# A change to a kernel

A Trainium2 kernel in raw Bass. Each change is traced through the code before it is run; then its result is given, and at the end why.

## The inputs

From the reference program:

~~~python
kernel_name = 'mk_xattn_ffn_d1_seqx_r8_71bc03'
~~~

The reference program's inputs, by name, type and shape:

~~~text
x: float32 [16, 128, 128]
ctx_1024: float32 [16, 128, 128]
L0_xattn_Wq: float32 [8, 64]
L0_xattn_bq: float32 [64]
L0_xattn_Wk: float32 [8, 64]
L0_xattn_bk: float32 [64]
L0_xattn_Wv: float32 [8, 64]
L0_xattn_bv: float32 [64]
L0_xattn_Wo: float32 [1024, 128]
L0_xattn_bo: float32 [128]
L0_ffn_router_w: float32 [128, 8]
L0_ffn_wv: float32 [8, 128, 512]
L0_ffn_sv: float32 [8, 1, 512]
L0_ffn_w: float32 [8, 128, 512]
L0_ffn_s: float32 [8, 1, 512]
L0_ffn_w1: float32 [8, 512, 128]
L0_ffn_s1: float32 [8, 1, 128]
~~~

## The kernel

This version passes the check below. Parts that the changes do not touch are left out, as marked.

~~~python
from contextlib import ExitStack
import concourse.bass as bass
from concourse import mybir
ALU = mybir.AluOpType
ACT = mybir.ActivationFunctionType
AX_X = mybir.AxisListType.X
F32 = mybir.dt.float32
I32 = mybir.dt.int32
U32 = mybir.dt.uint32
P = 128
NT = 16
G = 4
NG = NT // G
H = 16
HD = 8
DK = 64
E = 8
F = 512
FC = F // P
TOP = 2
ROWW = P + 2
TOKENS = NT * P
REGION = TOKENS + P
TILES = (TOP * TOKENS + E * (P - 1)) // P
SPARE = TOP * G
assert SPARE >= TILES - TOP * TOKENS // P
# ... lines 27 to 32 stand in the diff
EPS = 1e-5
SCALE = DK ** -0.5
def xattn_moe_kernel(nc, x, ctx, Wq, bq, Wk, bk, Wv, bv, Wo, bo, router_w, wv, sv, w, s, w1, s1, out):
    stack = ExitStack()
    with stack:
        def sb(name, shape, dt=F32):
            return stack.enter_context(nc.sbuf_tensor(name, shape, dt))
        def sem(name):
            return stack.enter_context(nc.semaphore(name))
        bank = [stack.enter_context(nc.psum_tensor(f"bank{i}", [P, 512], F32)) for i in range(8)]
        halves = {"at": 256}
        def in_bank7(*shape):
            many = 1
            for n in shape:
                many *= n
            at = slice(halves["at"], halves["at"] + many)
            halves["at"] += many
            assert halves["at"] <= 512
            if len(shape) == 1:
# ... lines 52 to 59 stand in the diff
        ones = sb("ones", [P, P])
        before = sb("before", [P, P])
        head_mask = sb("head_mask", [P, H])
        minus_half = sb("minus_half", [P, NT])
# ... lines 64 to 70 stand in the diff
        q9 = sb("q9", [HD + 1, DK])
# ... lines 72 to 87 left out
        x_sb = sb("x_sb", [P, NT, P])
# ... lines 89 to 92 left out
        rstd = sb("rstd", [P, NT])
        shift = sb("shift", [P, NT])
        vtmp = sb("vtmp", [P, NT])
        xn = sb("xn", [P, 2, P])
        xnT = sb("xnT", [P, G, P])
# ... lines 98 to 107 left out
        mv2 = sb("mv2", [P, NT, 2])
# ... lines 109 to 114 stand in the diff
        dest = sb("dest", [P, NT, TOP])
        gates_of = [sb(f"gates{b}", [P, G, TOP]) for b in range(2)]
# ... lines 117 to 119 left out
        order = sb("order", [P, G, E], U32)
# ... lines 121 to 128 stand in the diff
        n_tiles = sb("n_tiles", [P, E])
# ... lines 130 to 143 left out
        g_sb = sb("g_sb", [P, E * F])
        v_sb = sb("v_sb", [P, E * F])
        g_scale = sb("g_scale", [P, E * F])
        w1_sb = sb("w1_sb", [P, E * F])
        xs = sb("xs", [P, XB, ROWW])
        xsT = sb("xsT", [P, 2, P])
        g_tile = sb("g_tile", [P, 2, F])
        v_tile = sb("v_tile", [P, 2, F])
        yo = sb("yo", [P, XB, P])
        sv_rows = sb("sv_rows", [E * FC, P])
        sv_col = sb("sv_col", [P, E * FC])
# ... lines 155 to 165 left out
        ld_wv, ld_wg, ld_gs, ld_w1, ld_s1 = (sem(n) for n in ("ld_wv", "ld_wg", "ld_gs", "ld_w1", "ld_s1"))
# ... lines 167 to 172 left out
        xn_ready, xnT_psum, xnT_ready = sem("xn_ready"), sem("xnT_psum"), sem("xnT_ready")
        q_psum, qk_ready = sem("q_psum"), sem("qk_ready")
        sT_psum, sT_ready = sem("sT_psum"), sem("sT_ready")
        s_psum, max_ready, s_shifted = sem("s_psum"), sem("max_ready"), sem("s_shifted")
        p_ready, sum_ready, inv_ready, p_normed = (sem(n) for n in ("p_ready", "sum_ready", "inv_ready", "p_normed"))
# ... lines 178 to 184 stand in the diff
        rows_ready, xn2T_psum, xn2T_ready, logits_psum = (
            sem(n) for n in ("rows_ready", "xn2T_psum", "xn2T_ready", "logits_psum"))
        logits_shifted, logits_exp, picked_ready, gates_ready, rank_psum, pos_ready = (
            sem(n) for n in ("logits_shifted", "logits_exp", "picked_ready", "gates_ready", "rank_psum", "pos_ready"))
        route_step = sem("route_step")
        scattered = [sem(f"scattered{g}") for g in range(NG)]
        counts_psum, counts_read, table_step, early_ready, table_ready, spared = (
            sem(n) for n in ("counts_psum", "counts_read", "table_step", "early_ready", "table_ready", "spared"))
        prefilled = [sem(f"prefilled{g}") for g in range(NG)]
        xs_loaded = [sem(f"xs_loaded{b}") for b in range(XB)]
        y_sent = [sem(f"y_sent{b}") for b in range(XB)]
        xsT_psum, xsT_ready, gate_psum, val_psum = (
            sem(n) for n in ("xsT_psum", "xsT_ready", "gate_psum", "val_psum"))
        g_tile_ready, v_tile_ready = sem("g_tile_ready"), sem("v_tile_ready")
        act_ready, hid_ready, y_psum, yo_ready = (sem(n) for n in ("act_ready", "hid_ready", "y_psum", "yo_ready"))
# ... lines 200 to 216 stand in the diff
                return None
            return t, (AHEAD + j - lag) % 2
        def quarter_of(j, lag):
            return (AHEAD + j - lag) % G
        def q_bank(b):
            return bank[1 + 4 * b]
        def group_at(g, j, lag):
            if (AHEAD + j - lag) % G:
# ... lines 225 to 232 stand in the diff
            return not isinstance(t, int) or t >= 2
# ... lines 234 to 238 left out
        def values(eng, t, b, g0, g1):
            many = g1 - g0
            keys = ctx_sb[:, t, :].rearrange("p (g i) -> p g i", g=H)
            return eng.tensor_tensor(pv[:, b, g0:g1, :, :],
                                     probs[:, b, :, g0:g1].rearrange("p h g -> p g h").unsqueeze(3).to_broadcast([P, many, H, HD]),
                                     keys[:, g0:g1, :].unsqueeze(2).to_broadcast([P, many, H, HD]), ALU.mult)
# ... lines 245 to 270 left out
        with nc.Block() as block:
# ... lines 272 to 332 left out
            def _(pool):
                last_row, last_dest = pool.to_reg(ROWS - 1), pool.to_reg(TOP * TOKENS - 1)
                steps = [0]
                def built(ins):
                    steps[0] += 1
                    ins.then_inc(pool_set, 1)
                    pool.wait_ge(pool_set, steps[0])
                built(pool.memset(ident[:, :], 0.0))
                built(pool.affine_select(out=ident[:, :], in_=ident[:, :], compare_op=ALU.not_equal, fill=1.0,
                                         base=0, pattern=[[-1, P]], channel_multiplier=1))
                built(pool.memset(head_mask[:, :], SCALE))
                built(pool.affine_select(out=head_mask[:, :], in_=head_mask[:, :], compare_op=ALU.is_ge, fill=0.0,
                                         base=0, pattern=[[-HD, H]], channel_multiplier=1))
                built(pool.affine_select(out=head_mask[:, :], in_=head_mask[:, :], compare_op=ALU.is_ge, fill=0.0,
# ... lines 347 to 363 stand in the diff
                built(pool.memset(pad_rows[:, :, :], 0.0))
                built(pool.iota(pad_rows[:, :, P].bitcast(I32), pattern=[[0, G]], base=NOWHERE, channel_multiplier=0))
# ... lines 366 to 369 left out
                for g in range(NG):
# ... lines 371 to 381 left out
                    pool.tensor_tensor(shift[:, at], ones[:, at], vtmp[:, at], ALU.subtract).then_inc(ln1_shift, 1)
                def second_rstd(n, first=0, end=G, done=None):
                    done = n + 1 if done is None else done
                    at, of = slice(n * G + first, n * G + end), slice(first, end)
                    pool.wait_ge(mv2_ready, n * G + end)
# ... lines 387 to 393 stand in the diff
                def step(g, j):
                    if a := group_at(g, j, NORM):
                        second_rstd(a[0])
                    a = tile_at(g, j, 1)
                    if a and a[0] < NT - 1:
# ... lines 399 to 401 left out
                        pool.wait_ge(p_normed, t + 1)
# ... lines 403 to 420 stand in the diff
                        pool.wait_ge(rows_ready, (n + 2) * TOP)
                        pool.wait_ge(meta_ready, (n + 1) * 2)
                        pool.wait_ge(pos_ready, n + 2)
                    rows, pos = rows_of[last_group(n)], pos_of[last_group(n)]
                    for m in range(first, end):
                        if n >= EARLY_G and m and m % 2 == 0:
                            pool.wait_ge(scattered[n], 16 * m)
                        pool.indirect_dma_start(
                            out=routed[:, :],
                            out_offset=bass.IndirectOffsetOnAxis(ap=pos[:, m % TOP, m // TOP:m // TOP + 1], axis=0),
                            in_=rows[:, m // TOP, m % TOP, :], in_offset=None,
# ... lines 432 to 440 stand in the diff
                scatters(NG - 2, 1, G * TOP)
                scatters(NG - 1, 0, G * TOP)
# ... lines 443 to 452 left out
            def _(act):
# ... lines 454 to 463 left out
                def turn(g):
                    at = slice(g * G, g * G + G)
                    act.wait_ge(ld_ctx[g], 16)
                    nc.scalar.copy(ctx_ig[:, at, :, :],
                                   ctx_sb[:, at, :].rearrange("p t (h i) -> p t i h", h=H)).then_inc(ctx_turned, 1)
# ... lines 469 to 484 stand in the diff
                        if first_on(t):
                            act.wait_ge(s_psum, t)
# ... lines 487 to 517 stand in the diff
                        gates_in(a[0])
                def z_turned(t):
                    act.wait_ge(zT_psum, t + 1)
                    if second_on(t):
                        act.wait_ge(o_psum, t - 1)
# ... lines 523 to 529 stand in the diff
                    nc.scalar.copy(rows[:, :, :, P + 1], gates[:, :, :]).then_inc(meta_ready, 1)
# ... lines 531 to 544 left out
                def turned(n):
                    act.wait_ge(xn2T_psum, n + 2)
                    act.wait_ge(logits_psum, n + 1)
                    nc.scalar.copy(xn2T[:, :, :].rearrange("p t n -> p (t n)"), bank[6][:, :]).then_inc(xn2T_ready, 1)
                def rows_but_gates(n):
# ... lines 550 to 554 left out
                    for k in range(TOP):
                        nc.scalar.copy(rows[:, :, k, 0:P], xn2[:, :, :]).then_inc(rows_ready, 1)
                    nc.scalar.copy(rows_i[:, :, :, P], dest[:, bass.ds(n * G, G), :]).then_inc(meta_ready, 1)
# ... lines 558 to 573 stand in the diff
                def gelu(t, c):
                    act.wait_ge(gate_psum, t + 1)
                    if second_on(t):
                        act.wait_ge(hid_ready, t - 1)
                    nc.scalar.activation(act_sb[:, c % 2, :], bank[1 + c % 2][:, :],
# ... lines 579 to 624 stand in the diff
            @block.tensor
            def _(pe):
                pe.sem_inc(logits_psum, 1)
                pe.sem_inc(xn2T_psum, 1)
# ... lines 629 to 637 stand in the diff
                nc.tensor.transpose(bank[0][0:DK, 0:HD + 1], q9[:, :], ident[0:HD + 1, 0:HD + 1])
                nc.tensor.transpose(bank[0][0:DK, 16:17 + HD], k9[:, :], ident[0:HD + 1, 0:HD + 1])
                nc.tensor.transpose(bank[0][:, 32:33 + HD], v9[:, :], ident[0:HD + 1, 0:HD + 1]).then_inc(setup_pe, 1)
# ... lines 641 to 656 left out
                def value_turned():
                    pe.wait_ge(setup_dve, 4)
                    nc.tensor.transpose(bank[7][:, 0:P], o_projT[:, :], ident[:, :])
# ... lines 660 to 665 stand in the diff
                        if second_on(t):
                            pe.wait_ge(qk_ready, t - 1)
                        elif t == 0:
                            pe.wait_ge(setup_dve, 3)
# ... lines 670 to 687 stand in the diff
                            pe.wait_ge(sT_ready, t)
                        pe.wait_ge(qk_ready, t + 1)
                        for c in range(2):
                            part = bank[2][:, c * P:(c + 1) * P]
                            for i in range(HD):
# ... lines 693 to 702 stand in the diff
                                         q_proj[:, HD, :].unsqueeze(2).to_broadcast([P, H, H]), start=True, stop=False)
# ... lines 704 to 709 left out
                    if a := tile_at(g, j, 0):
                        t, b = a
                        pe.wait_ge(sT_ready, t + 1)
                        for c in range(2):
# ... lines 714 to 733 stand in the diff
                        mm = nc.tensor.matmul(bank[4][:, 0:P], pv[:, t % 2, key, :, :].rearrange("p h i -> p (h i)"), ident[:, :],
                                              start=(key == 0), stop=(key == H - 1), is_transpose=True)
                    mm.then_inc(zT_psum, 1)
                def output_sum(t):
                    pe.wait_ge(zT_ready, t + 1)
                    o = bank[4][:, P:2 * P]
                    nc.tensor.matmul(o, zT[:, t % 2, :], o_proj[:, :], start=True, stop=False)
                    nc.tensor.matmul(o, ones[0:HD + 1, :], out_bias[:, :], start=False, stop=False)
                    nc.tensor.matmul(o, ident[:, :], x_sb[:, t, :], start=False, stop=True).then_inc(o_psum, 1)
                def second_turn(n):
                    pe.wait_ge(xn2T_ready, n + 1)
                    for m in range(G):
                        pe.wait_ge(xn2_ready, n * G + (m + 1))
                        mm = nc.tensor.transpose(bank[6][:, m * P:m * P + P], xn2[:, m, :], ident[:, :])
                    mm.then_inc(xn2T_psum, 1)
# ... lines 749 to 756 left out
                    mm.then_inc(logits_psum, 1)
# ... lines 758 to 773 stand in the diff
                        pe.wait_ge(early_ready if t == 0 else table_ready, 1)
                    return pe.value_load(w_off[0:1, bass.ds(t, 1)], min_val=0, max_val=(E - 1) * F)
                def turn_rows(t, c, r):
                    pe.wait_ge(xs_loaded[c % XB], uses(r, c) * 16)
                    if first_on(t):
                        pe.wait_ge(xsT_ready, t)
                    nc.tensor.transpose(bank[0][:, 0:P], xs[:, c % XB, 0:P], ident[:, :]).then_inc(xsT_psum, 1)
# ... lines 781 to 812 left out
                def ffn(i, k):
# ... lines 814 to 817 left out
                    if a := ffn_tile(i, k, 0, (0,)):
# ... lines 819 to 828 stand in the diff
                products(0, 0)
# ... lines 830 to 850 left out
            def _(dve):
                v = nc.vector
                chain = [0]
                def small(ins):
                    chain[0] += 1
                    ins.then_inc(setup_step, 1)
# ... lines 857 to 863 stand in the diff
                    dve.wait_ge(ld_x[g], 16)
                    for t in range(g * G, g * G + G):
                        v.bn_stats(stats[:, t, :], x_sb[:, t, :]).then_inc(ln1_stats, 1)
# ... lines 867 to 896 left out
                def output_projection():
                    dve.wait_ge(setup_pe, 4)
                    v.tensor_copy(out_bias[0:HD, :], bank[7][0:HD, P:2 * P])
# ... lines 900 to 906 stand in the diff
                        if isinstance(t, int) and t in (0, G):
# ... lines 908 to 917 left out
                    if a := tile_at(g, j, 1):
# ... lines 919 to 923 left out
                        if a[0] == 1:
# ... lines 925 to 932 stand in the diff
                        positions(a[0])
# ... lines 934 to 936 left out
                def maximum(t):
                    b = t % 2
                    dve.wait_ge(s_psum, t + 1)
                    scores = bank[3][:, 0:H * H].rearrange("p (h g) -> p h g", h=H)
                    v.tensor_reduce(neg_max[:, b, :], scores, AX_X, ALU.max, negate=True).then_inc(max_ready, 1)
                    dve.wait_ge(max_ready, t + 1)
                    if second_on(t):
                        dve.wait_ge(p_ready, t - 1)
                    v.tensor_tensor(shifted[:, b, :, :], scores,
                                    neg_max[:, b, :].unsqueeze(2).to_broadcast([P, H, H]), ALU.add).then_inc(s_shifted, 1)
                def value_share(t, first=POOL_KEYS):
                    dve.wait_ge(p_normed, t + 1)
                    if second_on(t):
                        dve.wait_ge(zT_psum, t - 1)
                    values(v, t, t % 2, first, H).then_inc(pv_dve, 1)
                def normalise(t):
# ... lines 953 to 958 left out
                    v.tensor_tensor(probs[:, b, :, :], probs[:, b, :, :],
                                    rowinv[:, b, :].unsqueeze(2).to_broadcast([P, H, H]), ALU.mult).then_inc(p_normed, 1)
# ... lines 961 to 967 stand in the diff
                    return x.unsqueeze(2).to_broadcast
                def choices(n):
                    logits = bank[7][:, 0:G * E].rearrange("p (t e) -> p t e", t=G)
                    dve.wait_ge(logits_psum, n + 2)
                    v.memset(pause_dve[:, 1:2], 0.0)
                    for m in range(G):
                        v.max(top8[:, m, :], logits[:, m, :]).then_inc(route_step, 1)
                    dve.wait_ge(route_step, n * CHAIN + 4)
                    v.tensor_copy(best, top8[:, :, 0]).then_inc(route_step, 1)
                    v.tensor_tensor(r2[:, :, 0:E], logits, wide(top8[:, :, 0])([P, G, E]), ALU.subtract)
                    dve.wait_ge(route_step, n * CHAIN + 5)
                    v.tensor_tensor(r2[:, :, E:], top8[:, :, 0:TOP], wide(best)([P, G, TOP]),
                                    ALU.subtract).then_inc(logits_shifted, 1)
                    for m in range(G):
                        v.max_index(order[:, m, :], top8[:, m, :], logits[:, m, :]).then_inc(route_step, 1)
                    dve.wait_ge(route_step, n * CHAIN + 9)
                    v.tensor_tensor(pick[:, :, :, :], expert_col.unsqueeze(1).to_broadcast([P, TOP, G, E]),
# ... lines 985 to 991 stand in the diff
                    if not last_group(n) and n:
                        dve.wait_ge(scattered[n - 1], SENT)
                    dve.wait_ge(rank_psum, n + 1)
# ... lines 995 to 1012 stand in the diff
                def table(ins):
# ... lines 1014 to 1057 left out
                def late_rows():
# ... lines 1059 to 1071 stand in the diff
                    if second_on(t):
                        dve.wait_ge(y_psum, t - 1)
                    v.tensor_tensor(hid[:, c % 2, :], bank[3 + c % 2][:, :], act_sb[:, c % 2, :],
                                    ALU.mult).then_inc(hid_ready, 1)
                def gated(t, c):
# ... lines 1077 to 1080 left out
                    v.scalar_tensor_tensor(yo[:, c % XB, :], y_bank(t, c)[:, 0:P], xs[:, c % XB, P + 1:P + 2],
# ... lines 1082 to 1122 stand in the diff
                gated(4, 4)
# ... lines 1124 to 1156 left out
~~~

## The check

Each version is built for the chip and then run in the instruction-level simulator with its race detector on. The run must end, and the outputs must be finite and agree with the reference within bounds. A version can fail by a data race, a semaphore race, a deadlock, NaN or inf, wrong values, a read of memory that it has not written, or a refusal by the build. The simulator fills memory that was never written with NaN and refuses most reads of bytes that still belong to an earlier tile.

## Change 1, to the kernel above

~~~diff
--- before.py
+++ after.py
@@ -27,6 +27,7 @@
 EARLY_G = NG // 2
 EARLY = -(-(TOP * TOKENS * EARLY_G // NG - E * (P - 1)) // P)
 LEFT = TILES - EARLY
+assert REGION % P == 0
 ROWS = E * REGION + SPARE * P
 NOWHERE = 1 << 20
 XB = 12
@@ -52,8 +53,7 @@
                 return bank[7][:, at]
             return bank[7][:, at].rearrange("p (a b) -> p a b", a=shape[0])
         expert_col, best = in_bank7(G, E), in_bank7(G)
-        r_sum, r_inv = in_bank7(G), in_bank7(G)
-        group_sum, slot, place = in_bank7(E), in_bank7(G, E), in_bank7(TOP, G)
+        r_sum, r_inv, place = in_bank7(G), in_bank7(G), in_bank7(TOP, G)
         routed = nc.dram_tensor("routed", [ROWS, ROWW], F32, kind="Internal").ap()
         expert_out = nc.dram_tensor("expert_out", [TOP * TOKENS, P], F32, kind="Internal").ap()
         ident = sb("ident", [P, P])
@@ -64,7 +64,6 @@
         eps = sb("eps", [P, NT])
         pause_dve, pause_act = sb("pause_dve", [P, 2]), sb("pause_act", [P, 1])
         expert_no = sb("expert_no", [P, G, E])
-        region0 = sb("region0", [P, G, E])
         tile_edges = sb("tile_edges", [P, E, NT])
         tile_no = sb("tile_no", [P, TILES, E])
         pad_rows = sb("pad_rows", [P, G, ROWW])
@@ -109,6 +108,9 @@
         vtmp2 = sb("vtmp2", [P, G])
         centre2 = sb("centre2", [P, G])
         minus_one = sb("minus_one", [P, G])
+        root_p = sb("root_p", [P, G])
+        sum2 = sb("sum2", [P, NT])
+        squares = sb("squares", [P, 2, P])
         rstd2 = sb("rstd2", [P, G])
         shift2 = sb("shift2", [P, G])
         rows_of = [sb(f"rows{b}", [P, G, TOP, ROWW]) for b in range(2)]
@@ -121,8 +123,7 @@
         r2 = sb("r2", [P, G, E + TOP])
         r3 = sb("r3", [P, G, E + TOP])
         pick = sb("pick", [P, TOP, G, E])
-        picked = sb("picked", [P, G, E])
-        carry = sb("carry", [P, E])
+        picked_of = [sb(f"picked{b}", [P, G + 1, E]) for b in range(2)]
         slot_of = sb("slot_of", [P, TOP, G, E])
         pos_of = [sb(f"pos{b}", [P, TOP, G], I32) for b in range(2)]
         over = sb("over", [P, E, NT])
@@ -178,7 +179,8 @@
         pv_pool, pv_dve = sem("pv_pool"), sem("pv_dve")
         zT_psum, zT_ready, o_psum, x2_ready = (sem(n) for n in ("zT_psum", "zT_ready", "o_psum", "x2_ready"))
         sv_ready = sem("sv_ready")
-        st2_ready, w1_scaled, g_scaled = sem("st2_ready"), sem("w1_scaled"), sem("g_scaled")
+        st2_ready, w1_scaled = sem("st2_ready"), sem("w1_scaled")
+        mean2_ready = sem("mean2_ready")
         mv2_ready, eps2_ready, rstd2_ready, centre2_ready, shift2_ready = (
             sem(n) for n in ("mv2_ready", "eps2_ready", "rstd2_ready", "centre2_ready", "shift2_ready"))
         xn2_ready, carry_ready, meta_ready = sem("xn2_ready"), sem("carry_ready"), sem("meta_ready")
@@ -200,17 +202,14 @@
         CHUNKS = [(0, 4), (4, 4), (8, 4), (12, 3), (15, 1)]
         got_rows = [sem(f"got_rows{n}") for n in range(len(CHUNKS))]
         pair_sum, fin_ready, stored = sem("pair_sum"), sem("fin_ready"), sem("stored")
-        POOL_SET, EPS_SET = 17, 8
-        SHARE = E * FC // (G * (NG - 2))
+        POOL_SET, EPS_SET = 18, 9
+        SHARE, SHARE_FROM = 3, 2
         AHEAD = 2
         POOL_KEYS = 11
         NORM, LOGITS, PLACES = 6, 7, 8
         EARLY_TABLE = EARLY_G * G + 3
-        LAST_POOL_KEYS = 6
-        def sends(n):
-            return {9: 3, 10: 6, 11: G * TOP} if n < EARLY_G - 1 else {8: 2, 9: 5, 10: G * TOP}
-        GATES_SCALED = (0, 0, 0, 0, 2, 1, 1, 2, 2)
-        assert sum(GATES_SCALED) == E
+        ACT_STATS = NT - G
+        SENDS = {8: 3, 9: 5, 10: G * TOP}
         def tile_at(g, j, lag):
             t = g * G + (AHEAD + j - lag)
             if isinstance(t, int) and not 0 <= t < NT:
@@ -225,8 +224,10 @@
                 return None
             n = g + (AHEAD + j - lag) // G
             return None if isinstance(n, int) and not 0 <= n < NG else (n,)
-        def inner(g):
-            return 1 <= g < NG - 1
+        def picked_at(n):
+            return picked_of[n % 2][:, 0:G, :]
+        def carry_at(n):
+            return picked_of[n % 2][:, G, :]
         def last_group(n):
             return isinstance(n, int) and n == NG - 1
         def second_on(t):
@@ -347,17 +348,18 @@
                                          base=HD - 1, pattern=[[HD, H]], channel_multiplier=-1))
                 built(pool.memset(minus_half[:, :], -0.5))
                 built(pool.memset(minus_one[:, :], -1.0))
+                built(pool.memset(root_p[:, :], float(P) ** 0.5))
                 built(pool.memset(eps[:, :], EPS))
                 built(pool.memset(ones[:, :], 1.0))
                 built(pool.affine_select(out=before[:, :], in_=ones[:, :], compare_op=ALU.is_ge, fill=0.0,
                                          base=-1, pattern=[[1, P]], channel_multiplier=-1))
                 built(pool.iota(expert_no[:, :, :], pattern=[[0, G], [1, E]], base=0, channel_multiplier=0,
                                 allow_small_or_imprecise_dtypes=True))
-                built(pool.iota(region0[:, :, :], pattern=[[0, G], [REGION, E]], base=0, channel_multiplier=0,
+                built(pool.iota(carry_at(0), pattern=[[REGION // P, E]], base=0, channel_multiplier=0,
                                 allow_small_or_imprecise_dtypes=True))
                 built(pool.iota(dest[:, :, :], pattern=[[TOP * P, NT], [1, TOP]], base=0, channel_multiplier=TOP,
                                 allow_small_or_imprecise_dtypes=True))
-                built(pool.iota(tile_edges[:, :, :], pattern=[[0, E], [P, NT]], base=0, channel_multiplier=0,
+                built(pool.iota(tile_edges[:, :, :], pattern=[[REGION, E], [P, NT]], base=0, channel_multiplier=0,
                                 allow_small_or_imprecise_dtypes=True))
                 built(pool.iota(tile_no[:, :, :], pattern=[[1, TILES], [0, E]], base=0, channel_multiplier=0,
                                 allow_small_or_imprecise_dtypes=True))
@@ -387,7 +389,7 @@
                     pool.tensor_tensor(vtmp2[:, of], mv2[:, at, 1], eps[:, of], ALU.add).then_inc(eps2_ready, 1)
                     pool.wait_ge(eps2_ready, done)
                     pool.tensor_tensor(rstd2[:, of], vtmp2[:, of], minus_half[:, of], ALU.pow).then_inc(rstd2_ready, 1)
-                    pool.tensor_tensor(centre2[:, of], mv2[:, at, 0], minus_one[:, of], ALU.mult).then_inc(centre2_ready, 1)
+                    pool.tensor_tensor(centre2[:, of], mv2[:, at, 0], (minus_one if n == NG - 1 else root_p)[:, of], ALU.mult).then_inc(centre2_ready, 1)
                     pool.wait_ge(rstd2_ready, done)
                     pool.wait_ge(centre2_ready, done)
                     pool.tensor_tensor(shift2[:, of], centre2[:, of], rstd2[:, of], ALU.mult).then_inc(shift2_ready, 1)
@@ -403,18 +405,10 @@
                         if second_on(t):
                             pool.wait_ge(zT_psum, t - 1)
                         values(pool, t, b, 0, POOL_KEYS).then_inc(pv_pool, 1)
-                    first, last = (sum(GATES_SCALED[n] for n in range(len(GATES_SCALED)) if n < AHEAD + G * g + j + d) for d in (0, 1))
-                    for c in range(first, last):
-                        cols = slice(c * F, c * F + F)
-                        if c == 0:
-                            pool.wait_ge(ld_wg, 16)
-                            pool.wait_ge(ld_gs, 16)
-                        pool.tensor_tensor(g_sb[:, cols], g_sb[:, cols], g_scale[:, cols], ALU.mult).then_inc(g_scaled, 1)
                     for lag in range(PLACES, PLACES + G):
                         if a := group_at(g, j, lag):
-                            to_send = sends(a[0])
-                            if lag in to_send:
-                                scatters(a[0], to_send.get(lag - 1, 0), to_send[lag])
+                            if lag in SENDS:
+                                scatters(a[0], SENDS.get(lag - 1, 0), SENDS[lag])
                 def scatters(n, first, end):
                     if first == 0:
                         pool.wait_ge(prefilled[n], 16)
@@ -432,9 +426,6 @@
                             bounds_check=last_row).then_inc(scattered[n], 16)
                 for t in STEADY:
                     step(t // G, t % G)
-                pool.wait_ge(p_normed, NT)
-                pool.wait_ge(zT_psum, NT - 2)
-                values(pool, NT - 1, (NT - 1) % 2, 0, LAST_POOL_KEYS).then_inc(pv_pool, 1)
                 scatters(NG - 2, 0, 1)
                 second_rstd(NG - 1, 0, G - 1, NG)
                 second_rstd(NG - 1, G - 1, G, NG + 1)
@@ -469,16 +460,40 @@
                 def load_gelu():
                     nc.scalar.activation(pause_act[:, :], eps[:, 0:1], ACT.Gelu_apprx_tanh)
                 def step(g, j):
+                    now = g * G + j
+                    if a := tile_at(g, j, 3):
+                        residual(a[0])
                     if a := tile_at(g, j, -2):
                         t, b = a
-                        if isinstance(t, int) and t % G == 0:
+                        if t % G == 0:
                             act.wait_ge(ln1_shift, t // G + 1)
                         if second_on(t):
                             act.wait_ge(xnT_psum, t - 1)
-                        nc.scalar.activation(xn[:, b, :], x_sb[:, t, :], ACT.Identity, scale=rstd[:, bass.ds(t, 1)],
-                                             bias=shift[:, bass.ds(t, 1)]).then_inc(xn_ready, 1)
+                        nc.scalar.activation(xn[:, b, :], x_sb[:, t, :], ACT.Identity, scale=rstd[:, t:t + 1],
+                                             bias=shift[:, t:t + 1]).then_inc(xn_ready, 1)
+                    if a := tile_at(g, j, 3):
+                        second_mean(a[0])
+                    if now == SHARE_FROM:
+                        act.wait_ge(ld_w1, 16)
+                        act.wait_ge(sv_ready, 1)
+                    first = max(now - SHARE_FROM, 0) * SHARE
+                    for c in range(first, min(first + SHARE, E * FC) if now >= SHARE_FROM else 0):
+                        chunk = w1_sb[:, c * P:c * P + P]
+                        nc.scalar.activation(chunk, chunk, ACT.Copy, scale=sv_col[:, c:c + 1]).then_inc(w1_scaled, 1)
+                    if a := tile_at(g, j, 3):
+                        second_squares(a[0])
+                    if a := group_at(g, j, PLACES):
+                        logits_exponentials(a[0])
                     if a := tile_at(g, j, 1):
                         exponentials(a[0])
+                    if a := tile_at(g, j, -2):
+                        t, b = a
+                        act.wait_ge(xnT_psum, t + 1)
+                        if t >= G:
+                            act.wait_ge(s_psum, t - (G - 1))
+                        nc.scalar.copy(xnT[:, quarter_of(j, -2), :], bank[0][:, 0:P]).then_inc(xnT_ready, 1)
+                    if a := group_at(g, j, LOGITS):
+                        turned(a[0])
                     if a := tile_at(g, j, 0):
                         t, b = a
                         act.wait_ge(sT_psum, t + 1)
@@ -487,31 +502,12 @@
                         nc.scalar.copy(scoresT[:, :, :].rearrange("p c t -> p (c t)"),
                                        bank[2][:, 0:2 * P]).then_inc(sT_ready, 1)
                     for n, turns in enumerate(((-1, 0), (-1, 3), (0, 0), (0, 1))):
-                        if isinstance(g, int) and (g, j) == turns:
+                        if (g, j) == turns:
                             turn(n)
-                    if a := group_at(g, j, LOGITS):
-                        turned(a[0])
-                    if a := group_at(g, j, PLACES):
-                        logits_exponentials(a[0])
-                    if inner(g):
-                        share = (g - 1) * (G * SHARE) + j * SHARE
-                        for c in range(SHARE):
-                            chunk = w1_sb[:, bass.ds((share + c) * P, P)]
-                            nc.scalar.activation(chunk, chunk, ACT.Copy, scale=sv_col[:, bass.ds(share + c, 1)]).then_inc(w1_scaled, 1)
-                    elif (g, j) == (0, G - 1):
-                        act.wait_ge(ld_w1, 16)
-                        act.wait_ge(sv_ready, 1)
-                    if a := tile_at(g, j, -2):
-                        t, b = a
-                        act.wait_ge(xnT_psum, t + 1)
-                        if not isinstance(t, int) or t >= G:
-                            act.wait_ge(s_psum, t - (G - 1))
-                        nc.scalar.copy(xnT[:, quarter_of(j, -2), :], bank[0][:, 0:P]).then_inc(xnT_ready, 1)
                     if a := group_at(g, j, PLACES):
                         rows_but_gates(a[0])
                     if a := tile_at(g, j, 2):
                         z_turned(a[0])
-                        residual(a[0])
                     if a := group_at(g, j, NORM):
                         normed(a[0])
                     if a := group_at(g, j, PLACES):
@@ -523,7 +519,21 @@
                     nc.scalar.copy(zT[:, t % 2, :], bank[4][:, 0:P]).then_inc(zT_ready, 1)
                 def residual(t):
                     act.wait_ge(o_psum, t + 1)
-                    nc.scalar.copy(x_sb[:, t, :], bank[4][:, P:2 * P]).then_inc(x2_ready, 1)
+                    if t >= ACT_STATS:
+                        nc.scalar.copy(x_sb[:, t, :], bank[4][:, P:2 * P]).then_inc(x2_ready, 1)
+                    else:
+                        nc.scalar.activation(x_sb[:, t, :], bank[4][:, P:2 * P], ACT.Copy,
+                                             accum_out=sum2[:, t:t + 1]).then_inc(x2_ready, 1)
+                def second_mean(t):
+                    if t < ACT_STATS:
+                        act.wait_ge(x2_ready, t + 1)
+                        nc.scalar.activation(mv2[:, t, 0:1], sum2[:, t:t + 1], ACT.Copy,
+                                             scale=-float(P) ** -1.5).then_inc(mean2_ready, 1)
+                def second_squares(t):
+                    if t < ACT_STATS:
+                        act.wait_ge(mean2_ready, t + 1)
+                        nc.scalar.activation(squares[:, t % 2, :], x_sb[:, t, :], ACT.Square, scale=float(P) ** -0.5,
+                                             bias=mv2[:, t, 0:1], accum_out=mv2[:, t, 1:2]).then_inc(mv2_ready, 1)
                 def gates_in(n):
                     rows, gates = rows_of[last_group(n)], gates_of[last_group(n)]
                     act.wait_ge(gates_ready, n + 1)
@@ -558,16 +568,16 @@
                 def logits_exponentials(n):
                     act.wait_ge(logits_shifted, n + 1)
                     nc.scalar.activation(r3[:, :, :], r2[:, :, :], ACT.Exp).then_inc(logits_exp, 1)
-                def gate_weights(t, c):
+                def value_weights(t, c):
                     if isinstance(t, int) and t == 0:
                         act.wait_ge(early_ready, 1)
-                        act.wait_ge(g_scaled, E)
+                        act.wait_ge(ld_wv, 16)
                     if isinstance(t, int) and t == EARLY:
                         act.wait_ge(table_ready, 1)
                     at = act.value_load(w_off[0:1, bass.ds(t, 1)], min_val=0, max_val=(E - 1) * F)
                     if second_on(t):
                         act.wait_ge(val_psum, t - 1)
-                    nc.scalar.copy(g_tile[:, c % 2, :], g_sb[:, bass.ds(at, F)]).then_inc(g_tile_ready, 1)
+                    nc.scalar.copy(v_tile[:, c % 2, :], v_sb[:, bass.ds(at, F)]).then_inc(v_tile_ready, 1)
                 def rows_turned(t, c):
                     act.wait_ge(xsT_psum, t + 1)
                     nc.scalar.copy(xsT[:, c % 2, :], bank[0][:, 0:P]).then_inc(xsT_ready, 1)
@@ -579,46 +589,47 @@
                                          ACT.Gelu_apprx_tanh).then_inc(act_ready, 1)
                 def ffn(i, k):
                     if a := ffn_tile(i, k, 2, (2,)):
-                        gate_weights(*a[:2])
+                        value_weights(*a[:2])
                         rows_turned(*a[:2])
                     if a := ffn_tile(i, k, 1, (1,)):
                         gelu(*a[:2])
                 for t in STEADY:
                     step(t // G, t % G)
+                logits_exponentials(NG - 2)
+                residual(NT - 3)
                 exponentials(NT - 1)
-                logits_exponentials(NG - 2)
-                gate_weights(0, 0)
+                value_weights(0, 0)
                 z_turned(NT - 2)
                 rows_but_gates(NG - 2)
                 residual(NT - 2)
                 rows_turned(0, 0)
                 load_gelu()
+                z_turned(NT - 1)
                 gates_in(NG - 2)
-                z_turned(NT - 1)
-                gate_weights(1, 1)
+                value_weights(1, 1)
                 residual(NT - 1)
                 rows_turned(1, 1)
                 gelu(0, 0)
                 normed(NG - 1, 0, G - 1, NG)
                 normed(NG - 1, G - 1, G, NG + 1)
-                gate_weights(2, 2)
+                value_weights(2, 2)
                 gelu(1, 1)
                 rows_turned(2, 2)
                 turned(NG - 1)
-                gate_weights(3, 3)
+                value_weights(3, 3)
                 rows_turned(3, 3)
                 rows_but_gates(NG - 1)
                 logits_exponentials(NG - 1)
                 load_gelu()
                 gelu(2, 2)
                 gates_in(NG - 1)
-                gate_weights(4, 4)
+                value_weights(4, 4)
                 rows_turned(4, 4)
                 gelu(3, 3)
-                gate_weights(5, 5)
+                value_weights(5, 5)
                 rows_turned(5, 5)
                 gelu(4, 4)
-                gate_weights(6, 6)
+                value_weights(6, 6)
                 rows_turned(6, 6)
                 gelu(5, 5)
                 ffn_steps(act, ffn, 4)
@@ -629,9 +640,6 @@
                 def keep_warm(many):
                     for _ in range(many):
                         nc.tensor.matmul(bank[7][:, 0:P], ident[:, :], ident[:, :], start=True, stop=True)
-                def fill(many):
-                    for _ in range(many):
-                        nc.tensor.matmul(bank[0][:, P:2 * P], ident[:, :], ident[:, :], start=True, stop=True)
                 pe.wait_ge(pool_set, 2)
                 keep_warm(9)
                 pe.wait_ge(ld_small, 16 * len(SMALL))
@@ -660,6 +668,8 @@
                     nc.tensor.transpose(bank[7][0:HD, P:2 * P], out_biasT[:, :], ident[:, :]).then_inc(setup_pe, 1)
                 def step(g, j):
                     t_now = g * G + j
+                    if a := tile_at(g, j, 3):
+                        output_sum(a[0])
                     if a := tile_at(g, j, -1):
                         t, b = a
                         pe.wait_ge(xnT_ready, t + 1)
@@ -670,18 +680,20 @@
                         nc.tensor.matmul(q_bank(b)[:, 0:P], xnT[:, quarter_of(j, -1), :],
                                          q_proj[:, 0:HD, :].rearrange("p i h -> p (i h)"),
                                          start=True, stop=True).then_inc(q_psum, 1)
-                    if isinstance(g, int) and (g, j) == (-1, AHEAD):
+                    if (g, j) == (-1, AHEAD):
                         value_product()
                     if a := tile_at(g, j, -2):
                         t, b = a
-                        if t >= G:
-                            fill(1)
                         pe.wait_ge(xn_ready, t + 1)
                         if first_on(t):
                             pe.wait_ge(xnT_ready, t)
                         nc.tensor.transpose(bank[0][:, 0:P], xn[:, b, :], ident[:, :]).then_inc(xnT_psum, 1)
-                        if isinstance(t, int) and t < 2:
+                        if t < 2:
                             keep_warm(2)
+                    if a := group_at(g, j, LOGITS):
+                        second_turn(a[0])
+                    if t_now == EARLY_TABLE:
+                        counts(EARLY_G)
                     if a := tile_at(g, j, 0):
                         t, b = a
                         if first_on(t):
@@ -693,10 +705,6 @@
                                 mm = nc.tensor.matmul(part, qk[:, b, i, c * P:(c + 1) * P], ident[:, :],
                                                       start=(i == 0), stop=(i == HD - 1), is_transpose=True)
                         mm.then_inc(sT_psum, 1)
-                    if a := group_at(g, j, LOGITS):
-                        second_turn(a[0])
-                    if a := tile_at(g, j, 0):
-                        t, b = a
                         if first_on(t):
                             pe.wait_ge(s_shifted, t)
                         nc.tensor.matmul(bank[3][:, 0:H * H], xnT[:, quarter_of(j, 0), :],
@@ -714,20 +722,17 @@
                             mm = nc.tensor.matmul(bank[3][:, c * P:(c + 1) * P], scoresT[:, c, :], ident[:, :],
                                                   start=False, stop=(c == 1), is_transpose=True)
                         mm.then_inc(s_psum, 1)
-                    if a := tile_at(g, j, 2):
-                        output_sum(a[0])
-                    if t_now == EARLY_TABLE:
-                        counts(EARLY_G)
-                    if isinstance(g, int) and (g, j) == (-1, 3):
+                    if (g, j) == (-1, 3):
                         value_turned()
-                    if isinstance(g, int) and (g, j) == (0, G - 1):
+                    if (g, j) == (0, G - 1):
                         pe.wait_ge(ld_router, 16)
                 def value_sum(t):
                     if not first_on(t):
                         pe.wait_ge(sv_ready, 1)
                         pe.wait_ge(ld_bo, 16)
                     pe.wait_ge(pv_dve, t + 1)
-                    pe.wait_ge(pv_pool, t + 1)
+                    if t < NT - 1:
+                        pe.wait_ge(pv_pool, t + 1)
                     if first_on(t):
                         pe.wait_ge(x2_ready, t)
                     for key in range(H):
@@ -758,16 +763,16 @@
                 def places(n):
                     pe.wait_ge(picked_ready, n + 1)
                     rank = bank[7][:, 64:64 + G * E]
-                    flat = picked[:, :, :].rearrange("p t e -> p (t e)")
+                    flat = picked_at(n).rearrange("p t e -> p (t e)")
                     nc.tensor.matmul(rank, before[:, :], flat, start=True, stop=False)
                     for m in range(1, G):
                         nc.tensor.matmul(rank[:, m * E:], ones[:, :], flat[:, 0:(G - m) * E], start=False, stop=False)
-                    nc.tensor.matmul(rank, ones[:, :], carry[:, :].unsqueeze(1).to_broadcast([P, G, E]),
+                    nc.tensor.matmul(rank, ones[:, :], carry_at(n).unsqueeze(1).to_broadcast([P, G, E]),
                                      start=False, stop=True).then_inc(rank_psum, 1)
                 def counts(groups):
                     pe.wait_ge(carry_ready, groups)
                     pe.wait_ge(pos_ready, groups + 1)
-                    nc.tensor.matmul(bank[7][:, 128:128 + E], ones[:, :], carry[:, :], start=True, stop=True).then_inc(counts_psum, 1)
+                    nc.tensor.matmul(bank[7][:, 128:128 + E], ones[:, :], carry_at(groups), start=True, stop=True).then_inc(counts_psum, 1)
                 found = {}
                 def weights_of(t):
                     if isinstance(t, int) and t in (0, EARLY):
@@ -819,10 +824,11 @@
                         down(*a[:2])
                 for t in STEADY:
                     step(t // G, t % G)
+                output_sum(NT - 3)
+                places(NG - 2)
                 value_sum(NT - 2)
-                places(NG - 2)
+                turn_rows(0, 0, 0)
                 output_sum(NT - 2)
-                turn_rows(0, 0, 0)
                 value_sum(NT - 1)
                 turn_rows(1, 1, 0)
                 output_sum(NT - 1)
@@ -857,7 +863,6 @@
                     dve.wait_ge(setup_step, chain[0])
                 dve.sem_inc(pos_ready, 1)
                 small(v.memset(wv2[:, :], 0.0))
-                small(v.memset(carry[:, :], 0.0))
                 small(v.memset(early_end[:, 0:1], 0.0))
                 small(v.memset(early[:, E:], 0.0))
                 def statistics(g):
@@ -900,7 +905,7 @@
                     v.tensor_copy(expert_col, expert_no[:, :, :])
                     v.tensor_copy(o_proj[:, :], bank[7][:, 0:P])
                     v.tensor_copy(sv_col[:, :], bank[6][:, 0:E * FC]).then_inc(sv_ready, 1)
-                CHAIN = 14
+                CHAIN = 13
                 def step(g, j):
                     if a := tile_at(g, j, 0):
                         t, b = a
@@ -925,8 +930,6 @@
                             output_projection()
                     if a := tile_at(g, j, 2):
                         value_share(a[0])
-                    if a := tile_at(g, j, 3):
-                        second_statistics(a[0])
                     if a := tile_at(g, j, 1):
                         normalise(a[0])
                     if a := group_at(g, j, PLACES):
@@ -961,7 +964,7 @@
                 def second_statistics(t):
                     dve.wait_ge(x2_ready, t + 1)
                     v.bn_stats(stats2[:, t % G, :], x_sb[:, t, :]).then_inc(st2_ready, 1)
-                    dve.wait_ge(st2_ready, t + 1)
+                    dve.wait_ge(st2_ready, t - ACT_STATS + 1)
                     v.memset(pause_dve[:, 0:1], 0.0)
                     v.bn_aggr(mv2[:, t, :], stats2[:, t % G, :]).then_inc(mv2_ready, 1)
                 def wide(x):
@@ -985,7 +988,7 @@
                                     order[:, :, 0:TOP].rearrange("p t k -> p k t").unsqueeze(3).to_broadcast([P, TOP, G, E]),
                                     ALU.is_equal).then_inc(route_step, 1)
                     dve.wait_ge(route_step, n * CHAIN + 10)
-                    v.tensor_reduce(picked[:, :, :].rearrange("p t e -> p (t e)"),
+                    v.tensor_reduce(picked_at(n).rearrange("p t e -> p (t e)"),
                                     pick[:, :, :, :].rearrange("p k t e -> p (t e) k"), AX_X, ALU.add).then_inc(picked_ready, 1)
                 def positions(n):
                     gates, pos = gates_of[last_group(n)], pos_of[last_group(n)]
@@ -995,18 +998,16 @@
                     dve.wait_ge(logits_exp, n + 1)
                     v.tensor_reduce(r_sum, r3[:, :, 0:E], AX_X, ALU.add)
                     dve.wait_ge(picked_ready, n + 1)
-                    v.tensor_reduce(group_sum, picked[:, :, :].rearrange("p t e -> p e t"), AX_X, ALU.add)
+                    v.tensor_reduce(carry_at(n + 1), picked_of[n % 2][:, :, :].rearrange("p t e -> p e t"),
+                                    AX_X, ALU.add).then_inc(carry_ready, 1)
                     rank = bank[7][:, 64:64 + G * E].rearrange("p (t e) -> p t e", t=G)
-                    v.tensor_tensor(slot, rank, region0[:, :, :], ALU.add).then_inc(route_step, 1)
-                    dve.wait_ge(route_step, n * CHAIN + 11)
                     v.tensor_tensor(slot_of[:, :, :, :], pick[:, :, :, :],
-                                    slot.unsqueeze(1).to_broadcast([P, TOP, G, E]), ALU.mult).then_inc(route_step, 1)
+                                    rank.unsqueeze(1).to_broadcast([P, TOP, G, E]), ALU.mult).then_inc(route_step, 1)
                     v.reciprocal(r_inv, r_sum).then_inc(route_step, 1)
-                    v.tensor_tensor(carry[:, :], carry[:, :], group_sum, ALU.add).then_inc(carry_ready, 1)
-                    dve.wait_ge(route_step, n * CHAIN + 13)
+                    dve.wait_ge(route_step, n * CHAIN + 12)
                     v.tensor_reduce(place, slot_of[:, :, :, :], AX_X, ALU.add).then_inc(route_step, 1)
                     v.tensor_tensor(gates[:, :, :], r3[:, :, E:], wide(r_inv)([P, G, TOP]), ALU.mult).then_inc(gates_ready, 1)
-                    dve.wait_ge(route_step, n * CHAIN + 14)
+                    dve.wait_ge(route_step, n * CHAIN + 13)
                     v.tensor_copy(pos[:, :, :], place).then_inc(pos_ready, 1)
                     dve.wait_ge(carry_ready, n + 1)
                 tab = [0]
@@ -1059,13 +1060,15 @@
                     jumps_of(late, LEFT)
                     v.scalar_tensor_tensor(row_off[:, late], left_no[:, :], float(P), tile_row[:, late],
                                            ALU.mult, ALU.add).then_inc(table_ready, 1)
-                def value_weights(t, c):
+                def gate_weights(t, c):
                     if isinstance(t, int) and t == 0:
-                        dve.wait_ge(ld_wv, 16)
+                        dve.wait_ge(ld_wg, 16)
+                        dve.wait_ge(ld_gs, 16)
                     at = dve.value_load(w_off[0:1, bass.ds(t, 1)], min_val=0, max_val=(E - 1) * F)
                     if second_on(t):
-                        dve.wait_ge(val_psum, t - 1)
-                    v.tensor_copy(v_tile[:, c % 2, :], v_sb[:, bass.ds(at, F)]).then_inc(v_tile_ready, 1)
+                        dve.wait_ge(gate_psum, t - 1)
+                    v.tensor_tensor(g_tile[:, c % 2, :], g_sb[:, bass.ds(at, F)], g_scale[:, bass.ds(at, F)],
+                                    ALU.mult).then_inc(g_tile_ready, 1)
                 def hidden(t, c):
                     dve.wait_ge(val_psum, t + 1)
                     dve.wait_ge(act_ready, t + 1)
@@ -1082,41 +1085,42 @@
                                            s1_sb[:, bass.ds(off, P)], ALU.mult, ALU.mult).then_inc(yo_ready, 1)
                 def ffn(i, k):
                     if a := ffn_tile(i, k, 2, (2,)):
-                        value_weights(*a[:2])
+                        gate_weights(*a[:2])
                     if a := ffn_tile(i, k, 1, (1,)):
                         hidden(*a[:2])
                     if a := ffn_tile(i, k, 0, (0,)):
                         gated(*a[:2])
                 for t in STEADY:
                     step(t // G, t % G)
+                choices(NG - 2)
+                maximum(NT - 1)
                 value_share(NT - 2)
-                value_weights(0, 0)
-                maximum(NT - 1)
-                choices(NG - 2)
                 normalise(NT - 1)
-                value_share(NT - 1, LAST_POOL_KEYS)
+                gate_weights(0, 0)
+                value_share(NT - 1, 0)
                 positions(NG - 2)
+                second_statistics(NT - 4)
                 second_statistics(NT - 3)
                 second_statistics(NT - 2)
-                value_weights(1, 1)
+                gate_weights(1, 1)
                 second_statistics(NT - 1)
                 hidden(0, 0)
-                value_weights(2, 2)
+                gate_weights(2, 2)
                 left_table()
                 hidden(1, 1)
-                value_weights(3, 3)
+                gate_weights(3, 3)
                 gated(0, 0)
                 choices(NG - 1)
                 hidden(2, 2)
-                value_weights(4, 4)
+                gate_weights(4, 4)
                 positions(NG - 1)
                 gated(1, 1)
                 hidden(3, 3)
-                value_weights(5, 5)
+                gate_weights(5, 5)
                 gated(2, 2)
                 late_tiles()
                 hidden(4, 4)
-                value_weights(6, 6)
+                gate_weights(6, 6)
                 gated(3, 3)
                 experts_of(late, LEFT)
                 hidden(5, 5)
~~~

### Trace

1. Hunks in order.
 - Constants: an assert on `REGION % P`; `group_sum` and `slot` leave bank 7, `place` moves.
 - SBUF: `region0`, `picked` and `carry` go; `root_p`, `sum2`, `squares` and `picked_of` (two of [P, G+1, E]) come.
 - Semaphores: `g_scaled` out, `mean2_ready` in. `POOL_SET` 18, `EPS_SET` 9, `SHARE` 3 from step 2, `ACT_STATS` 12, one `SENDS` table.
 - Pool: `root_p` memset, carry iota, `tile_edges` stepped by REGION, `centre2` factor, gate scaling removed, last Pool key share removed.
 - ACT: step reordered; `residual` gains an accumulator; `second_mean` and `second_squares` added; `value_weights` replaces `gate_weights`.
 - PE: `fill` removed; `output_sum` at lag 3; `second_turn` and `counts` earlier; `places` and `counts` read `picked_of`.
 - DVE: `CHAIN` 13, steady `second_statistics` removed, `positions` shortened, `gate_weights` multiplies, tail reordered.

2. Setup count. Built instructions: ident 2, head_mask 3, minus_half, minus_one, root_p (8), eps (9), ones, before, expert_no, carry, dest, tile_edges, tile_no, pad memset, pad iota = 18. Both constants agree.

3. Carry arithmetic. REGION is 2176 = 17·128. The iota puts 17e on every partition, and the matmul with `ones` sums 128 of them to 2176e, which replaces `region0`. `positions(n)` reduces all five rows of `picked_of[n % 2]` into `carry_at(n + 1)`, in the other buffer. `counts` then returns the count plus 2176e, and `tile_edges` carries the same offset. The remaining table lines are left out.

4. Can `choices(n)` overwrite `picked_of[n % 2]` too early? Its readers are `places(n-2)`, which `positions(n-2)` awaits by `rank_psum`, and the carry reduction, awaited by `dve.wait_ge(carry_ready, n + 1)`. `counts(2)` reads buffer 0 row G; the next write there is in `positions(3)`, behind `rank_psum` 4, and PE issued `counts(2)` long before. PE matmuls complete in program order, so this closes.

5. New second-norm statistics. `sum2` is written with `x2_ready`. `second_mean` waits for `x2_ready` t+1 and writes −sum·P^−1.5, which is −mean/√P. `second_squares` waits for `mean2_ready` and sums (x/√P − mean/√P)², the variance. Pool multiplies column 0 by √P for groups 0 to 2 and by −1 for group 3, whose tiles 12 to 15 come from `bn_aggr`. Values agree.

6. Is `mv2_ready` now a race between ACT and DVE? ACT gives 12 increments and DVE 4. DVE's first follows `x2_ready` 13, made by `residual(12)` at step 13, after `second_squares(11)` at step 12 on ACT's strict FIFO. The thirteenth increment cannot overtake the twelfth. Closed.

7. Bank 4. The tail shows the steady loop ending at step 13. At step s, PE does `output_sum(s-1)`, which needs `zT_ready` s, given by `z_turned(s-1)` at ACT step s−1. ACT's `residual(s-1)` follows, and `value_sum(s)` waits for `x2_ready` s. Reads and writes of bank 4 alternate. In the tail `value_sum(15)` waits for `x2_ready` 15 from `residual(14)`, already earlier in ACT's order. No cycle shows.

8. Weights. From step 2, three chunks a step reach 32 at step 12. `g_tile` is rewritten behind `gate_psum` t−1 and `v_tile` behind `val_psum` t−1, matching readers two tiles back. `gate_weights` waits for `ld_wg` and `ld_gs`. The last tile's Pool keys are covered by `value_share(NT - 1, 0)`, with the `pv_pool` wait skipped for t = 15.

9. `positions`, counted for n = 0. `choices` leaves `route_step` at 10. Then `slot_of` makes 11, `reciprocal` 12, `place` 13. The waits are 12 and 13, so `CHAIN` is right. `slot_of` takes one PSUM input, `rank`, and one SBUF input, `pick`, which is legal.

10. What orders `r_sum`? `v.tensor_reduce(r_sum, r3[:, :, 0:E], AX_X, ALU.add)` has no increment. `dve.wait_ge(picked_ready, n + 1)` follows, but that semaphore was raised in `choices(n)`, before `r_sum` was issued. Next come the carry reduction (raising `carry_ready`, not yet awaited), `slot_of`, and `v.reciprocal(r_inv, r_sum)`. The first wait on anything issued after the reduction is `route_step` n·CHAIN+12, and that stands behind the reciprocal.

11. Did the old code order this pair? There `slot` raised `route_step` to 11 and `dve.wait_ge(route_step, n * CHAIN + 11)` stood before `reciprocal`. Completion of `slot` implied completion of the earlier `r_sum`. The change deletes both, so that edge is gone for each of the four groups.

12. Does Vector queue order suffice? The Trainium skill's Vector engine page says the drain does not make a same-engine read-after-write safe. It also reports that one intervening Vector instruction removed the stale read on the chip, and here there are two. That measurement argues for right values, but is not a semaphore order. The kernel awaits a producer even with an instruction between: `place` is awaited at 13 although the `gates` product stands before the copy. A detector that wants a semaphore would report bank 7's `r_sum` bytes.

13. Other bank 7 traffic. `counts(2)` waits for `pos_ready` 3, and the copy of `place` is DVE's last bank 7 access in `positions(1)`. `places(2)` waits for `picked_ready` 3, after `choices(2)` has finished there. Both close.

14. Scatters. At lags 8, 9 and 10, groups 0 and 1 go out at steps 6 to 8 and 10 to 12. They wait for rows, meta and positions made in the same or earlier steps, and none of those producers waits on a later Pool step. Group 2 stays in the tail.

15. Weighing. Counts, values and the printed cross-engine orders hold. The one lost edge is the write of `r_sum` to its read by `reciprocal`, first met in `positions(0)` on every schedule. The forecast is a data race there. The doubt is whether the detector accepts Vector queue order across two intervening instructions.

Verdict before the run: it fails with a data race (chance of passing: 36 in 100).

### Result

The version failed with a data race.

~~~text
RaceCondition: Single-core race (core 0)
READ(bank7) without proper synchronization with prior op WRITE(bank7) which is DVE instruction #121, but this READ is only synchronized with DVE instructions through #119.
Prior Instruction I-4690 : DVE TensorReduce wait:S[logits_exp]>=1 out=[dt.float32@bank7_set+292:[[512, 128], [1, 4]]] in=[dt.float32@r3_set:[[40, 128], [10, 4], [1, 8]]] op=AluOpType.add axis=AxisListType.X 
Current Instruction I-4694 : DVE Reciprocal out=[dt.float32@bank7_set+296:[[512, 128], [1, 4]]] in=[dt.float32@bank7_set+292:[[512, 128], [1, 4]]]  update:S[route_step]++1
~~~

## Trying a fix

Step 10 found it: prior #121 is the bank7+292 reduction into `r_sum`, and I-4694 is `reciprocal`, synchronised only through #119. A repair needs a completion wait covering `r_sum`. `carry_ready` n+1, raised by the next-issued reduction, supplies it without changing `CHAIN`.

~~~diff
--- before.py
+++ after.py
@@ -1004,4 +1004,5 @@
                     v.tensor_tensor(slot_of[:, :, :, :], pick[:, :, :, :],
                                     rank.unsqueeze(1).to_broadcast([P, TOP, G, E]), ALU.mult).then_inc(route_step, 1)
+                    dve.wait_ge(carry_ready, n + 1)
                     v.reciprocal(r_inv, r_sum).then_inc(route_step, 1)
                     dve.wait_ge(route_step, n * CHAIN + 12)
~~~

The carry reduction is issued after `r_sum` on Vector, so its completion covers that write before `reciprocal` reads it. Its increment is issued before the new wait, so no deadlock arises there, and no count or space changes. `r_inv`, `slot_of` and `place` remain covered by the waits at 12 and 13. The remaining risk is a fault later than `positions(0)` that this race hid, in the later groups, the table code or the reordered tail. Chance of passing: 77 in 100.

The patched version passed the check.

The pass confirms that a completion wait between the write of `r_sum` and `reciprocal` removes the race, and that no later fault had been hidden from this check; the patched version was not run on a chip. The patch cures the fault. The closing `carry_ready` wait in `positions` is now redundant but harmless.

## Why change 1 failed

The deciding rule is the one the race message applies: Vector queue order does not synchronise a write with a later read. It takes a wait that proves the write complete, such as one that counts an increment made by the write or by a Vector compute instruction issued after it, or an explicit drain between the two. Before the change, the increment of the `slot` sum and the wait for it protected `r_sum`.

The Trainium skill's Vector engine page agrees that the drain does not make such a read safe, but measured that one intervening Vector instruction removes the stale read. Two stand here, so likely only the checker objects; this pair in PSUM on a chip: not run.

The trace in hindsight. Steps 10 and 11 decided it: the unawaited write of `r_sum`, and the deleted wait at 11 that had covered it.

The counts of steps 2, 3, 8 and 9 hold: 18 setup instructions, 17·128 = 2176, 32 chunks reached at step 12, and `route_step` at 10, 11, 12 and 13 in the first group.

The result settles the doubt of steps 12 and 15: the detector does not accept queue order across two intervening instructions. The patched version keeps the statistics, carry, bank 4 and scatter changes and passes, so those closures held in the simulator.

Step 3 leaned on left-out table lines; step 7 inferred the steady range from the tail, and the steady call of `value_sum` is not printed.

To carry over. When a change removes a wait on a Vector instruction, with or without the instruction itself, list every earlier write on that queue whose completion the wait also proved, and check that each later reader still has a wait.
